# A change to a kernel

A Trainium2 kernel in Tile. Each change is traced through the code before it is run; then its result is given, and at the end why.

## The reference

~~~python
import numpy as np
import jax
import jax.numpy as jnp
def _softmax(x, axis=-1):
    return jax.nn.softmax(x, axis=axis)
def _gelu(x):
    return jax.nn.gelu(x, approximate=True)
def _silu(x):
    return jax.nn.silu(x)
def _sigmoid(x):
    return jax.nn.sigmoid(x)
def _layernorm(x, axis=-1, eps=1e-05):
    m = jnp.mean(x, axis=axis, keepdims=True)
    v = jnp.var(x, axis=axis, keepdims=True)
    return (x - m) / jnp.sqrt(v + eps)
def _scatter_add(tgt, idx, src, axis=0):
    return tgt.at[idx].add(src)
def _segment_sum(src, seg, n):
    return jax.ops.segment_sum(src, seg, n)
kernel_name = 'mk_cond_resid_d2_seqx_r4_6ac99e'
def setup_inputs(seed: int=0):
    np.random.seed(seed)
    _w = jnp.asarray
    def _rec_inputs():
        import jax
        import jax.numpy as jnp
        _rk = jax.random.key(seed)
        x = -0.000125 + 0.9999 * jax.random.normal(jax.random.fold_in(_rk, 1), (16, 256, 256), jnp.float32)
        _lenS = 256 - jax.random.randint(jax.random.fold_in(_rk, 7), (16,), 0, max(1, 256 // 4) + 1, jnp.int32)
        _lenS2 = 256 - jax.random.randint(jax.random.fold_in(_rk, 8), (16,), 0, max(1, 256 // 4) + 1, jnp.int32)
        cond_1024 = jax.random.uniform(jax.random.fold_in(_rk, 11), (16, 256), jnp.float32, 0.0, 0.999927)
        return (x, cond_1024)
    x, cond_1024 = _rec_inputs()
    def _L0_cond_setup():
        import jax, jax.numpy as jnp
        import numpy as np
        DT = 0.001
        key = jax.random.key(seed)
        k1, k2 = jax.random.split(key)
        inputs = jax.random.normal(k1, (16, 512, 256), dtype=jnp.float32)
        initial_state = jax.random.uniform(k2, (16, 256), dtype=jnp.float32)
        return {'inputs': inputs, 'initial_state': initial_state}
    _L0_cond_all = _L0_cond_setup()
    _L0_cond_in = {k: v for k, v in _L0_cond_all.items() if k in ()}
    del _L0_cond_all
    def _L1_cond_setup():
        import jax, jax.numpy as jnp
        import numpy as np
        D, HS, HE, E, K = (256, 512, 256, 8, 2)
        B, T = (4, 256)
        N_SHARED = 1
        key = jax.random.key(seed)
        ks = jax.random.split(key, 9)
        g = lambda k, shape, s: jax.random.normal(k, shape, jnp.float32) * s
        return {'x': g(ks[0], (B, T, D), 1.0), 't_emb': g(ks[1], (B, D), 1.0), 'router_W': g(ks[2], (2 * D, E), 0.01), 'router_bias': jnp.zeros((E,), jnp.float32), 'w1': g(ks[3], (D, HS), 0.02), 'w3': g(ks[4], (D, HS), 0.02), 'w2': g(ks[5], (HS, D), 0.02), 'W1e': g(ks[6], (E, D, HE), 0.02), 'W2e': g(ks[7], (E, HE, D), 0.02)}
    _L1_cond_all = _L1_cond_setup()
    _L1_cond_in = {k: v for k, v in _L1_cond_all.items() if k in ('router_W', 'router_bias', 'w1', 'w3', 'w2', 'W1e', 'W2e')}
    del _L1_cond_all
    return {'x': x, 'cond_1024': cond_1024, 'L1_cond_router_W': _L1_cond_in['router_W'], 'L1_cond_router_bias': _L1_cond_in['router_bias'], 'L1_cond_w1': _L1_cond_in['w1'], 'L1_cond_w3': _L1_cond_in['w3'], 'L1_cond_w2': _L1_cond_in['w2'], 'L1_cond_W1e': _L1_cond_in['W1e'], 'L1_cond_W2e': _L1_cond_in['W2e']}
def reference(x, cond_1024, L1_cond_router_W, L1_cond_router_bias, L1_cond_w1, L1_cond_w3, L1_cond_w2, L1_cond_W1e, L1_cond_W2e):
    import jax
    import jax.numpy as jnp
    def _L0_cond_ref(inputs, initial_state):
        import jax, jax.numpy as jnp
        import numpy as np
        DT = 0.001
        rates = jax.nn.relu(inputs) * DT
        c = initial_state[:, None, :] + jnp.cumsum(rates, axis=1)
        fl = jnp.floor(c)
        prev = jnp.concatenate([jnp.floor(initial_state)[:, None, :], fl[:, :-1, :]], axis=1)
        spikes = fl - prev
        return spikes / DT
    def _L1_cond_ref(x, t_emb, router_W, router_bias, w1, w3, w2, W1e, W2e):
        import jax, jax.numpy as jnp
        import numpy as np
        D, HS, HE, E, K = (256, 512, 256, 8, 2)
        B, T = (4, 256)
        N_SHARED = 1
        Bb, Tt, C = x.shape
        xf = x.reshape(-1, C)
        tf = jnp.broadcast_to(t_emb[:, None, :], (Bb, Tt, C)).reshape(-1, C)
        N = xf.shape[0]
        shared = jax.nn.silu(xf @ w1) * (xf @ w3) @ w2
        s = jax.nn.sigmoid((jnp.concatenate([xf, tf], axis=-1) @ router_W).astype(jnp.float32))
        sel_scores = s + router_bias
        _, topk_idx = jax.lax.top_k(sel_scores, K)
        s_sel = jnp.take_along_axis(s, topk_idx, axis=1)
        denom = s_sel.sum(axis=1, keepdims=True)
        gates = jnp.where(denom > 1e-09, s_sel / (denom + 1e-09), 1.0 / K).astype(x.dtype)
        combine = jnp.zeros((N, E), x.dtype).at[jnp.arange(N)[:, None], topk_idx].add(gates)
        h = jax.nn.gelu(jnp.einsum('nc,ech->enh', xf, W1e), approximate=False)
        y = jnp.einsum('enh,ehc->enc', h, W2e)
        routed = jnp.einsum('ne,enc->nc', combine, y)
        return ((shared + routed) / (N_SHARED + K)).reshape(Bb, Tt, C)
    x = x + _L0_cond_ref(x, cond_1024)
    x = x + _L1_cond_ref(x, cond_1024, L1_cond_router_W, L1_cond_router_bias, L1_cond_w1, L1_cond_w3, L1_cond_w2, L1_cond_W1e, L1_cond_W2e)
    return x
_drawn_inputs = setup_inputs
def setup_inputs(seed=0):
    import zlib
    import numpy as np
    out = dict(_drawn_inputs(seed))
    spreads = {'L1_cond_router_bias': (0.0, 0.646)}
    factors = {'L1_cond_router_W': 5.024, 'L1_cond_W1e': 4.891, 'L1_cond_W2e': 4.037}
    for name, (base, spread) in spreads.items():
        noise = np.random.default_rng([zlib.crc32(name.encode()), seed]).standard_normal(out[name].shape)
        drawn = base * np.exp(spread * noise) if base else spread * noise
        out[name] = jnp.asarray(drawn.astype(out[name].dtype))
    for name, factor in factors.items():
        out[name] = (out[name] * factor).astype(out[name].dtype)
    return out
~~~

## The kernel

This version passes the check below.

~~~python
import itertools
from contextlib import ExitStack
import numpy as np
import concourse.bass as bass
import concourse.tile as tile
from concourse import mybir
from concourse.ap import dram_disjoint_views
from concourse.bass import ts
from concourse.masks import make_identity
from concourse._compat import with_exitstack
F32 = mybir.dt.float32
BF16 = mybir.dt.bfloat16
I32 = mybir.dt.int32
AF = mybir.ActivationFunctionType
ALU = mybir.AluOpType
AX = mybir.AxisListType
PSUM = bass.MemoryType.PSUM
DRAM = bass.MemoryType.DRAM
PE = mybir.EngineType.PE
SP = mybir.EngineType.SP
ACT = mybir.EngineType.Activation
DVE = mybir.EngineType.DVE
DT = 0.001
SPIKE = float(np.float32(1.0) / np.float32(DT))
THIRD = float(np.float32(1.0) / np.float32(3.0))
BIG = 3.0e38
LOWEST = -87.0
P = 128
N = 512
SEG = 16
TOPK = 2
@with_exitstack
def kernel_body(
    ctx: ExitStack,
    tc: tile.TileContext,
    x: bass.AP,
    cond: bass.AP,
    router_w: bass.AP,
    router_b: bass.AP,
    w1: bass.AP,
    w3: bass.AP,
    w2: bass.AP,
    w1e: bass.AP,
    w2e: bass.AP,
    out: bass.AP,
):
    nc = tc.nc
    B, T, D = x.shape
    HS = w1.shape[1]
    E, _, HE = w1e.shape
    NT = B * T
    KD = D // P
    KH = HE // P
    KS = HS // P
    Q = 32
    NQ = P // Q
    NB = N // T
    J = N // P
    G = KD * NB
    NCHUNK = NT // N
    NTT = NT // P
    NSEG = T // SEG
    NBLK = NT * TOPK // P + E - 1
    REGION = NT + P
    EW = KD * HE + KH * D
    AT = 4
    ROW = D + 2
    const = ctx.enter_context(tc.tile_pool(name="const", bufs=1))
    xin = ctx.enter_context(tc.tile_pool(name="xin", bufs=2))
    prep = ctx.enter_context(tc.tile_pool(name="prep", bufs=2))
    tmp = ctx.enter_context(tc.tile_pool(name="tmp", bufs=1))
    rt = ctx.enter_context(tc.tile_pool(name="rt", bufs=2))
    keepp = ctx.enter_context(tc.tile_pool(name="keepp", bufs=NCHUNK))
    hid = ctx.enter_context(tc.tile_pool(name="hid", bufs=2))
    blk = ctx.enter_context(tc.tile_pool(name="blk", bufs=3))
    dram = ctx.enter_context(tc.tile_pool(name="dram", bufs=1, space=DRAM))
    p_h = ctx.enter_context(tc.tile_pool(name="p_h", bufs=3, space=PSUM))
    p_t = ctx.enter_context(tc.tile_pool(name="p_t", bufs=3, space=PSUM))
    p_acc = ctx.enter_context(tc.tile_pool(name="p_acc", bufs=2, space=PSUM))
    xf = x.rearrange("b t d -> (b t) d")
    of = out.rearrange("b t d -> (b t) d")
    xs = dram.tile([E * REGION + P, ROW], F32, name="xs")
    dram2 = ctx.enter_context(tc.tile_pool(name="dram2", bufs=1, space=DRAM))
    ys = dram2.tile([NT * TOPK, D], F32, name="ys")
    NPAIR = NT * TOPK // P
    xs_w = dram_disjoint_views(xs, NPAIR + E + 1)
    ys_w = dram_disjoint_views(ys, NBLK)
    def load_x(i, pieces=1):
        xn = xin.tile([P, J, D], F32, tag="xn", name=f"xn_{i}")
        src = xf[ts(i, N), :].rearrange("(j p) d -> p j d", p=P)
        for h in range(pieces):
            js = ts(h, J // pieces)
            (nc.sync, nc.scalar)[h % 2].dma_start(out=xn[:, js], in_=src[:, js])
        return xn
    xns = {0: load_x(0, 2)}
    cond_n = const.tile([B, D], F32)
    nc.scalar.dma_start(out=cond_n, in_=cond)
    rw = const.tile([P, 2 * KD, 32], F32)
    nc.vector.memset(rw, 0.0)
    nc.scalar.dma_start(
        out=rw[:, :, :E], in_=router_w.rearrange("(k p) e -> p k e", p=P)
    )
    rb = const.tile([P, E], F32)
    nc.scalar.dma_start(out=rb, in_=router_b.partition_broadcast(P))
    w1_sb = const.tile([P, KD, HS], F32)
    w3_sb = const.tile([P, KD, HS], F32)
    w2_sb = const.tile([P, KS, D], F32)
    nc.sync.dma_start(out=w1_sb, in_=w1.rearrange("(k p) h -> p k h", p=P))
    nc.sync.dma_start(out=w3_sb, in_=w3.rearrange("(k p) h -> p k h", p=P))
    xns[1] = load_x(1)
    nc.sync.dma_start(out=w2_sb, in_=w2.rearrange("(s p) d -> p s d", p=P))
    we = const.tile([P, E * EW], F32)
    we_v = we.rearrange("p (e k h) -> p e k h", e=E, h=HE)
    def load_experts(g):
        for k in range(KD):
            nc.sync.dma_start(
                out=we_v[ts(g, Q), :, k],
                in_=w1e[:, (g * KD + k) * Q :][:, :Q, :].rearrange("e f h -> f e h"),
            )
        es = ts(g, 2)
        for k in range(KH):
            nc.sync.dma_start(
                out=we_v[:, es, KD + k], in_=w2e[es, ts(k, P), :].rearrange("e p d -> p e d")
            )
    ident = const.tile([P, P], F32)
    make_identity(nc, ident)
    quad = const.tile([P, NQ], F32)
    nc.vector.tensor_reduce(quad, ident.rearrange("p (g r) -> p g r", r=Q), AX.X, ALU.add)
    spread = const.tile([P, NQ, Q], F32)
    for g in range(NQ):
        nc.gpsimd.tensor_copy(spread[:, g], ident[:, P - Q :])
    spread = spread.rearrange("p g r -> p (g r)")
    keep = const.tile([P, KD * N], F32)
    nc.gpsimd.memset(keep, 1.0)
    nc.gpsimd.memset(keep.rearrange("p (s q) -> p s q", q=SEG)[:, :, 0:1], 0.0)
    order = const.tile([P, J, E], F32)
    region = const.tile([P, J, E], F32)
    for e in range(E):
        nc.gpsimd.memset(order[:, :, e : e + 1], float(E - e))
        nc.gpsimd.memset(region[:, :, e : e + 1], float(e * REGION))
    ones_b = const.tile([P, P], BF16)
    nc.gpsimd.memset(ones_b, 1.0)
    before_b = const.tile([P, P], BF16)
    nc.gpsimd.memset(before_b, 1.0)
    nc.gpsimd.affine_select(
        out=before_b,
        in_=before_b,
        compare_op=ALU.is_gt,
        fill=0.0,
        base=0,
        pattern=[[1, P]],
        channel_multiplier=-1,
    )
    bidx_i = const.tile([P, 1], I32)
    nc.gpsimd.iota(bidx_i, pattern=[[0, 1]], base=0, channel_multiplier=1)
    twice_i = const.tile([P, NTT + 1], I32)
    nc.gpsimd.iota(twice_i[:, :NTT], pattern=[[2 * P, NTT]], base=0, channel_multiplier=2)
    nc.gpsimd.iota(twice_i[:, NTT:], pattern=[[0, 1]], base=NT * TOPK, channel_multiplier=0)
    zero = const.tile([P, ROW], F32)
    nc.gpsimd.memset(zero, 0.0)
    nc.gpsimd.tensor_copy(zero[:, D : D + 1], twice_i[:, NTT:])
    nc.gpsimd.dma_start(out=xs_w[NPAIR + E][E * REGION :, :], in_=zero)
    bidx = const.tile([P, 1], F32)
    counts_b = [const.tile([P, E], BF16, name=f"counts_b{i}") for i in range(2)]
    nc.vector.memset(counts_b[0], 0.0)
    chosen = [const.tile([P, NTT, E], F32, name=f"chosen{q}") for q in range(TOPK)]
    sig = const.tile([P, NTT, E], F32)
    x1s, x1ts = {}, {}
    for i in range(NCHUNK):
        x1ts[i] = keepp.tile([P, J, ROW], F32, tag="x1t", name=f"x1t_{i}")
        nc.gpsimd.tensor_copy(x1ts[i][:, :, D], twice_i[:, ts(i, J)])
    cond_t = const.tile([P, KD, B], F32)
    rc = const.tile([P, NCHUNK], F32)
    def turn_cond():
        pc = p_t.tile([P, KD, B], F32, tag="pt", name="pc")
        for k in range(KD):
            nc.tensor.transpose(pc[:, k, :], cond_n[:, ts(k, P)], ident[:B, :B])
        nc.vector.tensor_copy(cond_t, pc)
    cond_fl = const.tile([P, KD, B], F32)
    def cond_floor():
        whole = const.tile([P, KD, B], I32, name="whole")
        nc.scalar.copy(whole, cond_t)
        nc.vector.tensor_tensor(cond_fl, whole, cond_t, ALU.is_gt)
        nc.vector.tensor_tensor(cond_fl, whole, cond_fl, ALU.subtract)
    def cond_logits():
        cond_v = cond_t.rearrange("p k (i b) -> p k i b", b=NB)
        prc = p_t.tile([P, NCHUNK], F32, tag="pt", name="prc")
        for j in range(J):
            for k in range(KD):
                nc.tensor.matmul(
                    prc[ts(j, 32), :],
                    lhsT=rw[:, KD + k, :],
                    rhs=cond_v[:, k, :, j * P // T],
                    start=(k == 0),
                    stop=(k == KD - 1),
                )
        nc.vector.tensor_copy(rc, prc)
    def elementwise(i, groups):
        xn = xns.pop(i)
        xt = prep.tile([P, KD, N], F32, tag="xt", name=f"xt_{i}")
        rates = tmp.tile([P, NB, KD, T], F32, tag="rates", name=f"rates_{i}")
        for bs in groups:
            whole = len(bs) == NB
            for g in range(KD if whole else 1):
                ks = [g] if whole else range(KD)
                js = range(bs[0] * T // P, (bs[-1] + 1) * T // P)
                cols = slice(js[0] * P, (js[-1] + 1) * P)
                pt = p_t.tile(
                    [P, len(ks), len(js), P], F32, tag="pt", name=f"pt_{i}_{bs[0]}_{g}"
                )
                for k in ks:
                    for j in js:
                        nc.tensor.transpose(
                            pt[:, k - ks[0], j - js[0], :], xn[:, j, ts(k, P)], ident
                        )
                pt = pt.rearrange("p k j n -> p k (j n)")
                sl = slice(ks[0], ks[-1] + 1)
                nc.scalar.activation(
                    rates[:, bs[0] : bs[-1] + 1, sl].rearrange("p b k t -> p k b t"),
                    pt.rearrange("p k (b t) -> p k b t", t=T),
                    AF.Relu,
                    scale=DT,
                )
                nc.scalar.copy(xt[:, sl, cols], pt)
        if i + 2 < NCHUNK:
            xns[i + 2] = load_x(i + 2)
        yield
        def cut(t, bs):
            return t[:, bs[0] : bs[-1] + 1].rearrange("p b k t -> p (b k t)")
        seg = tmp.tile([P, NB, KD, T], F32, tag="tb", name=f"seg_{i}")
        tot = tmp.tile([P, NB, KD, NSEG], F32, tag="tot", name=f"tot_{i}")
        base = tmp.tile([P, NB, KD, NSEG], F32, tag="base", name=f"base_{i}")
        cs = tmp.tile([P, NB, KD, T], F32, tag="ta", name=f"cs_{i}")
        nc.vector.memset(tot[:, :, :, 0:1], 0.0)
        for bs in groups:
            n = len(bs) * KD * T
            seg_c = cut(seg, bs)
            nc.vector.tensor_tensor_scan(
                seg_c, keep[:, :n], cut(rates, bs), 0.0, ALU.mult, ALU.add
            )
            if bs is groups[0]:
                yield
            nc.vector.tensor_copy(
                cut(tot, bs).rearrange("p (g s) -> p g s", s=NSEG)[:, :, 1:],
                seg_c.rearrange("p (g s q) -> p g s q", s=NSEG, q=SEG)[:, :, : NSEG - 1, SEG - 1],
            )
            base_c = cut(base, bs)
            nc.vector.tensor_tensor_scan(
                base_c, keep[:, : n // SEG], cut(tot, bs), 0.0, ALU.mult, ALU.add
            )
            nc.vector.tensor_tensor(
                cut(cs, bs).rearrange("p (s q) -> p s q", q=SEG),
                seg_c.rearrange("p (s q) -> p s q", q=SEG),
                base_c[:, :, None].to_broadcast([P, n // SEG, SEG]),
                ALU.add,
            )
        yield
        ri = tmp.tile([P, NB, KD, T], I32, tag="tc", name=f"ri_{i}")
        for bs in groups:
            for b in bs:
                for k in range(KD):
                    nc.scalar.activation(
                        cs[:, b, k, :],
                        cs[:, b, k, :],
                        AF.Identity,
                        bias=cond_t[:, k, i * NB + b : i * NB + b + 1],
                    )
            nc.scalar.copy(cut(ri, bs), cut(cs, bs))
        yield
        W = T + 1
        fl = tmp.tile([P, NB, KD, W], F32, tag="tb", name=f"fl_{i}")
        nc.vector.tensor_copy(
            fl[:, :, :, 0].rearrange("p b k -> p k b"), cond_fl[:, :, ts(i, NB)]
        )
        x1 = keepp.tile([P, KD, N], F32, tag="x1", name=f"x1_{i}", bufs=6)
        x1s[i] = x1
        for bs in groups:
            up = cut(cs, bs)
            nc.vector.tensor_tensor(up, cut(ri, bs), up, ALU.is_gt)
            f = cut(fl, bs).rearrange("p (g t) -> p g t", t=W)
            nc.vector.tensor_tensor(
                f[:, :, 1:],
                cut(ri, bs).rearrange("p (g t) -> p g t", t=T),
                up.rearrange("p (g t) -> p g t", t=T),
                ALU.subtract,
            )
            if bs is groups[0]:
                yield
            for b in bs:
                f = fl[:, b]
                nc.vector.tensor_tensor(
                    x1[:, :, ts(b, T)], f[:, :, 1:], f[:, :, :T], ALU.subtract
                )
            if bs is groups[0]:
                yield
            for b in bs:
                cols = ts(b, T)
                nc.vector.scalar_tensor_tensor(
                    x1[:, :, cols], x1[:, :, cols], SPIKE, xt[:, :, cols], ALU.mult, ALU.add
                )
        yield
    def route(i):
        x1, x1t = x1s[i], x1ts[i]
        def small(tag, shape=(P, J, E), dt=F32):
            return rt.tile(list(shape), dt, tag=tag, name=f"{tag}_{i}")
        def wide(a):
            return a[:, :, None].to_broadcast([P, J, E])
        pl = p_t.tile([P, P], F32, tag="pt", name=f"pl_{i}")
        for k in range(KD):
            for j in range(J):
                nc.tensor.matmul(
                    pl[ts(j, 32), :],
                    lhsT=rw[:, k, :],
                    rhs=x1[:, k, ts(j, P)],
                    start=(k == 0),
                    stop=(k == KD - 1),
                )
        yield
        lt = small("lt", (P, P))
        nc.vector.tensor_scalar(lt, pl, rc[:, i : i + 1], LOWEST, ALU.add, ALU.max)
        yield
        pn = p_t.tile([P, J, 32], F32, tag="pt", name=f"pn_{i}")
        nc.tensor.transpose(pn.rearrange("p j e -> p (j e)"), lt, ident)
        s = sig[:, ts(i, J), :]
        ex = small("ex")
        nc.scalar.activation(ex, pn[:, :, :E], AF.Exp, scale=-1.0)
        yield
        nc.vector.tensor_scalar(ex, ex, 1.0, None, ALU.add)
        nc.vector.reciprocal(s, ex)
        sel = small("sel")
        nc.vector.tensor_tensor(sel, s, rb[:, None, :].to_broadcast([P, J, E]), ALU.add)
        def first_best(sc, q, key_at):
            best = small(f"best{q}", (P, J))
            nc.vector.tensor_reduce(best, sc, AX.X, ALU.max)
            key = small(f"key{q}")
            nc.vector.tensor_tensor(key, sc, wide(best), ALU.is_equal)
            nc.vector.tensor_tensor(key, key, order, ALU.mult)
            nc.vector.tensor_reduce(key_at, key, AX.X, ALU.max)
            hot = chosen[q][:, ts(i, J), :]
            nc.vector.tensor_tensor(hot, key, wide(key_at), ALU.is_equal)
            return hot
        hots = [first_best(sel, 0, x1t[:, :, D + 1])]
        sel2 = small("sel2")
        nc.vector.scalar_tensor_tensor(sel2, hots[0], -BIG, sel, ALU.mult, ALU.add)
        hots.append(first_best(sel2, 1, small("second", (P, J))))
        hot = small("hot", dt=BF16)
        nc.vector.tensor_tensor(hot, hots[0], hots[1], ALU.add)
        yield
        pr = p_t.tile([P, J, E], F32, tag="pt", name=f"pr_{i}")
        nc.tensor.matmul(pr, lhsT=before_b, rhs=hot, start=True, stop=False)
        for d in range(1, J):
            nc.tensor.matmul(
                pr[:, d:, :], lhsT=ones_b, rhs=hot[:, : J - d, :], start=False, stop=False
            )
        nc.tensor.matmul(
            pr,
            lhsT=ones_b,
            rhs=counts_b[i % 2][:, None, :].to_broadcast([P, J, E]),
            start=False,
            stop=True,
        )
        seen = small("seen", (P, E))
        nc.vector.tensor_reduce(seen, hot.rearrange("p j e -> p e j"), AX.X, ALU.add)
        nc.vector.tensor_tensor(counts_b[(i + 1) % 2], counts_b[i % 2], seen, ALU.add)
        yield
        for h in range(J // 2):
            px = p_t.tile([P, 2, D], F32, tag="pt", name=f"px_{i}_{h}")
            for q in range(2):
                for k in range(KD):
                    nc.tensor.transpose(px[:, q, ts(k, P)], x1[:, k, ts(2 * h + q, P)], ident)
            nc.scalar.copy(x1t[:, ts(h, 2), :D], px)
        yield
        row = small("row")
        nc.vector.tensor_tensor(row, pr, region, ALU.add)
        mine = small("mine", (P, TOPK, J, E))
        at = small("at", (P, TOPK, J))
        for q in range(TOPK):
            nc.vector.tensor_tensor(mine[:, q], row, hots[q], ALU.mult)
        nc.vector.tensor_reduce(at, mine, AX.X, ALU.add)
        at_i = small("at_i", (P, TOPK, J), I32)
        nc.vector.tensor_copy(at_i, at)
        yield
        for j in range(J):
            for q in range(TOPK):
                nc.gpsimd.indirect_dma_start(
                    out=xs_w[(i * J + j) * TOPK + q][:, :],
                    out_offset=bass.IndirectOffsetOnAxis(ap=at_i[:, q, j : j + 1], axis=0),
                    in_=x1t[:, j, :],
                    in_offset=None,
                )
        yield
    hts = {}
    def shared_hidden(i, slices):
        ht = hts[i] = hid.tile([P, KS, N], F32, tag="ht", name=f"hs_{i}")
        x1 = x1s[i]
        for cols in slices:
            n = cols.stop - cols.start
            for u in range(KS):
                ps = []
                for w in (w1_sb, w3_sb):
                    ph = p_h.tile([P, n], F32, tag="ph", name=f"ph_{i}_{u}_{cols.start}_{len(ps)}")
                    for k in range(KD):
                        nc.tensor.matmul(
                            ph,
                            lhsT=w[:, k, ts(u, P)],
                            rhs=x1[:, k, cols],
                            start=(k == 0),
                            stop=(k == KD - 1),
                        )
                    ps.append(ph)
                    yield n / N / 2, len(ps) == 2
                act = hid.tile([P, n], F32, tag="act", name=f"as_{i}_{u}_{cols.start}")
                nc.scalar.activation(act, ps[0], AF.Silu)
                nc.vector.tensor_tensor(ht[:, u, cols], act, ps[1], ALU.mult)
                yield 0, False
    def shared_out(i):
        ht = hts.pop(i)
        wide = 1 if i == NCHUNK - 1 else 2
        for h in range(J // wide):
            pa = p_acc.tile([P, wide, D], F32, tag="acc", name=f"pa_{i}_{h}")
            for q in range(wide):
                for s in range(KS):
                    nc.tensor.matmul(
                        pa[:, q, :],
                        lhsT=ht[:, s, ts(wide * h + q, P)],
                        rhs=w2_sb[:, s, :],
                        start=(s == 0),
                        stop=(s == KS - 1),
                    )
                yield 0.5, q == wide - 1
            bs = x1ts[i][:, ts(h, wide), :D]
            nc.vector.scalar_tensor_tensor(bs, pa, THIRD, bs, ALU.mult, ALU.add)
            part_done(i, h * wide, wide)
            yield 0, False
    done = {t: 0 for t in range(NTT)}
    def part_done(i, j, n):
        for t in range(i * J + j, i * J + j + n):
            done[t] += 1
        if all(done[t] == 2 for t in range(i * J + j, i * J + j + n)):
            eng = nc.sync if i == NCHUNK - 1 else nc.gpsimd
            eng.dma_start(
                out=of[ts(i, N), :].rearrange("(j p) d -> p j d", p=P)[:, j : j + n],
                in_=x1ts[i][:, j : j + n, :D],
            )
    def all_shared():
        for i in range(NCHUNK):
            yield from shared_hidden(i, [slice(0, T), slice(T, N)] if i == 0 else [slice(0, N)])
            if i > 0:
                yield from shared_out(i - 1)
        yield from shared_out(NCHUNK - 1)
    shared = all_shared()
    owed = [False]
    def unit(n=1, whole=True):
        while n > 0:
            got, owed[0] = next(shared)
            n -= got
        if whole and owed[0]:
            _, owed[0] = next(shared)
    ALL = [range(NB)]
    with tc.manual_schedule(engines={PE, ACT, DVE}):
        el = elementwise(0, [[b] for b in range(NB)])
        next(el)
        turn_cond()
        for _ in range(2):
            next(el)
        cond_floor()
        for _ in el:
            pass
        cond_logits()
        unit(1)
        el = elementwise(1, ALL)
        next(el)
    for i in range(1, NCHUNK):
        ro = route(i - 1)
        nxt = elementwise(i + 1, ALL) if i + 1 < NCHUNK else iter(())
        next(ro)
        next(el, None)
        unit()
        next(ro)
        next(el, None)
        next(ro)
        next(el, None)
        next(ro)
        unit()
        next(ro)
        next(el, None)
        next(ro)
        next(nxt, None)
        unit(1 + (i > 3 and i % 3 != 2))
        next(ro)
        next(el, None)
        next(ro)
        next(el, None)
        if 1 <= i <= E // 2:
            load_experts(i - 1)
        el = nxt
    last = ctx.enter_context(ExitStack())
    last.enter_context(tc.manual_schedule(engines={PE, DVE, ACT}))
    nc.vector.tensor_copy(bidx, bidx_i)
    ro = route(NCHUNK - 1)
    next(ro)
    unit(0.5)
    next(ro)
    next(ro)
    next(ro)
    unit(2, whole=False)
    next(ro)
    next(ro)
    pcnt = p_t.tile([P, E], F32, tag="pt", name="pcnt")
    nc.tensor.matmul(pcnt, lhsT=ones_b, rhs=counts_b[NCHUNK % 2], start=True, stop=True)
    next(ro)
    next(ro)
    ends_i = const.tile([P, E], I32)
    nc.vector.tensor_tensor(ends_i, pcnt, region[:, 0, :], ALU.add)
    FITS = "made on the chip from counts that add up to the number of rows"
    for e in range(E):
        end = nc.values_load(
            ends_i[0:1, e : e + 1],
            engines=[SP],
            min_val=e * REGION,
            max_val=e * REGION + NT,
            skip_runtime_bounds_check_because=FITS,
        )
        nc.sync.dma_start(out=xs_w[NPAIR + e][bass.ds(end, P), :], in_=zero)
    nblk_i = const.tile([P, E], I32)
    nc.vector.tensor_scalar(nblk_i, pcnt, float(P - 1), None, ALU.add)
    nc.vector.tensor_scalar(nblk_i, nblk_i, 7, None, ALU.arith_shift_right)
    nblk = const.tile([P, E], F32)
    nc.vector.tensor_copy(nblk, nblk_i)
    ends = const.tile([P, E], F32)
    nc.vector.tensor_tensor_scan(ends, keep[:, 1 : E + 1], nblk, 0.0, ALU.mult, ALU.add)
    past = const.tile([P, E], F32)
    nc.vector.tensor_scalar(past, ends, bidx, None, ALU.is_le)
    which = const.tile([P, 1], F32)
    nc.vector.tensor_reduce(which, past, AX.X, ALU.add)
    nc.vector.tensor_tensor(past, past, nblk, ALU.mult)
    first = const.tile([P, 1], F32)
    nc.vector.tensor_reduce(first, past, AX.X, ALU.add)
    nc.vector.tensor_tensor(first, bidx, first, ALU.subtract)
    nc.vector.tensor_scalar(first, first, float(P), None, ALU.mult)
    table_f = const.tile([P, 2], F32)
    nc.vector.scalar_tensor_tensor(
        table_f[:, 0:1], which, float(REGION), first, ALU.mult, ALU.add
    )
    nc.vector.tensor_scalar(table_f[:, 0:1], table_f[:, 0:1], float(E * REGION), None, ALU.min)
    nc.vector.tensor_scalar(table_f[:, 1:2], which, float(E - 1), float(EW), ALU.min, ALU.mult)
    table = const.tile([P, 2], I32)
    nc.vector.tensor_copy(table, table_f)
    diag = const.tile([P, P], BF16)
    nc.vector.tensor_scalar(which, which, -1.0, float(E), ALU.mult, ALU.add)
    nc.vector.tensor_scalar(diag, ident, which, None, ALU.mult)
    unit(2.5)
    pcode = p_t.tile([P, NBLK], F32, tag="pt", name="pcode")
    nc.tensor.matmul(pcode, lhsT=ones_b, rhs=diag[:, :NBLK], start=True, stop=True)
    code = const.tile([P, NBLK], F32)
    nc.vector.tensor_copy(code, pcode)
    unit(3)
    block, groups = {}, {}
    to = const.tile([P, NBLK], I32)
    def load_block(b):
        row = nc.values_load(
            table[b : b + 1, 0:1],
            engines=[SP, ACT],
            min_val=0,
            max_val=E * REGION,
            skip_runtime_bounds_check_because=FITS,
        )
        if b % AT == 0:
            groups[b // AT] = blk.tile(
                [P, AT, NQ, KD * Q + ROW - D], F32, tag="xb", name=f"xb_{b // AT}"
            )
        xb = groups[b // AT][:, b % AT]
        rows = xs[bass.ds(row, P), :].rearrange("(g r) f -> r g f", r=Q)
        for q in range(NQ):
            n = KD * Q if q < NQ - 1 else KD * Q + ROW - D
            (nc.sync if q < NQ - 1 else nc.scalar).dma_start(
                out=xb[ts(q, Q), :, :n], in_=rows[:, :, q * KD * Q :][:, :, :n]
            )
        block[b] = {"xb": xb}
    def load_w(b):
        off = nc.values_load(
            table[b : b + 1, 1:2],
            engines=[DVE],
            min_val=0,
            max_val=(E - 1) * EW,
            skip_runtime_bounds_check_because=FITS,
        )
        w = blk.tile([P, KD * HE], F32, tag="w1e", name=f"w1e_{b}")
        nc.vector.tensor_copy(w, we[:, bass.ds(off, KD * HE)])
        block[b]["w"] = w.rearrange("p (k h) -> p k h", k=KD)
    def turn_x(b):
        xt = blk.tile([P, NQ, KD, Q], F32, tag="xbt", name=f"xbt_{b}")
        nc.vector.transpose(
            xt.rearrange("p g k r -> p g (k r)"), block[b].pop("xb")[:, :, : KD * Q]
        )
        block[b]["xt"] = xt
    def places(g):
        bs = slice(g * AT, min((g + 1) * AT, NBLK))
        n = bs.stop - bs.start
        pm = p_t.tile([P, AT, NQ, ROW - D], F32, tag="pt", name=f"pm_{g}")
        last = slice(P - Q, P)
        nc.tensor.matmul(
            pm[:, :n],
            lhsT=spread[last],
            rhs=groups.pop(g)[last, :n, :, KD * Q :],
            start=True,
            stop=True,
        )
        at = blk.tile([P, AT, NQ], F32, tag="at", name=f"at_{g}", bufs=2)
        at = at[:, :n]
        shape = [P, n, NQ]
        nc.vector.tensor_tensor(
            at, pm[:, :n, :, 1], code[:, bs][:, :, None].to_broadcast(shape), ALU.is_equal
        )
        nc.vector.tensor_tensor(at, at, pm[:, :n, :, 0], ALU.add)
        nc.vector.tensor_tensor(at, at, quad[:, None, :].to_broadcast(shape), ALU.mult)
        with nc.allow_low_precision(reason="one whole number and zeros are added"):
            nc.vector.tensor_reduce(to[:, bs], at, AX.X, ALU.add)
    def up(b):
        w, xt = block[b].pop("w"), block[b].pop("xt")
        ph = p_h.tile([P, KH, P], F32, tag="ph", name=f"phe_{b}")
        for m in range(KH):
            for k in range(KD):
                nc.tensor.matmul(
                    ph[:, m, :].rearrange("p (g r) -> p g r", r=Q),
                    lhsT=w[:, k, ts(m, P)],
                    rhs=xt[:, :, k, :],
                    start=(k == 0),
                    stop=(k == KD - 1),
                )
        ht = blk.tile([P, KH, P], F32, tag="ht", name=f"hbt_{b}")
        nc.scalar.activation(ht, ph, AF.Gelu)
        block[b]["ht"] = ht
    def down(b):
        ht = block[b].pop("ht")
        off = nc.values_load(
            table[b : b + 1, 1:2],
            engines=[PE],
            min_val=0,
            max_val=(E - 1) * EW,
            skip_runtime_bounds_check_because=FITS,
        )
        py = p_acc.tile([P, D], F32, tag="acc", name=f"py_{b}")
        for k in range(KH):
            nc.tensor.matmul(
                py,
                lhsT=ht[:, k, :],
                rhs=we[:, bass.ds(off + KD * HE + k * D, D)],
                start=(k == 0),
                stop=(k == KH - 1),
            )
        yb = blk.tile([P, D], F32, tag="yb", name=f"yb_{b}", bufs=4)
        nc.scalar.copy(yb, py)
        nc.gpsimd.indirect_dma_start(
            out=ys_w[b][:, :],
            out_offset=bass.IndirectOffsetOnAxis(ap=to[:, b : b + 1], axis=0),
            in_=yb,
            in_offset=None,
            bounds_check=NT * TOPK - 1,
            oob_is_err=False,
        )
        del block[b]
    gates = const.tile([P, TOPK, NTT], F32)
    def make_gates():
        for q in range(TOPK):
            nc.vector.tensor_tensor(chosen[q], sig, chosen[q], ALU.mult)
            nc.vector.tensor_reduce(gates[:, q, :], chosen[q], AX.X, ALU.add)
            yield
        den = const.tile([P, NTT], F32, name="den")
        nc.vector.tensor_tensor(den, gates[:, 0, :], gates[:, 1, :], ALU.add)
        ok = const.tile([P, NTT], F32, name="ok")
        nc.vector.tensor_scalar(ok, den, 1e-9, None, ALU.is_gt)
        nc.vector.tensor_scalar(den, den, 1e-9, None, ALU.add)
        nc.vector.reciprocal(den, den)
        nc.vector.tensor_tensor(den, den, ok, ALU.mult)
        nc.vector.tensor_scalar(ok, ok, -0.5, 0.5, ALU.mult, ALU.add)
        yield
        for q in range(TOPK):
            nc.vector.tensor_tensor(gates[:, q, :], gates[:, q, :], den, ALU.mult)
            nc.vector.tensor_tensor(gates[:, q, :], gates[:, q, :], ok, ALU.add)
        nc.vector.tensor_scalar(gates, gates, THIRD, None, ALU.mult)
        yield
    AHEAD = 6
    gating = make_gates()
    for b in range(AHEAD):
        load_block(b)
    load_w(0)
    for b in range(NBLK + 2):
        if b < NBLK:
            turn_x(b)
        if b == 0:
            unit(1)
        if b + 1 < NBLK:
            load_w(b + 1)
        if b % AT == 1 and b < NBLK:
            places(b // AT)
        if 0 <= b - 1 < NBLK:
            up(b - 1)
        if 0 <= b - 2 < NBLK:
            down(b - 2)
        if b + AHEAD < NBLK:
            load_block(b + AHEAD)
        if b >= 8:
            next(gating, None)
    last.close()
    ycs = {}
    BACK = ("rates", "ta", "tb", "tc")
    LAST = NCHUNK - 1
    pairs = [
        (i, h) for i in [*range(LAST - 2), LAST, LAST - 2, LAST - 1] for h in range(J // 2)
    ]
    def fetch(n):
        if n < len(pairs):
            i, h = pairs[n]
            yc = tmp.tile([P, 2, TOPK, D], F32, tag=BACK[n % len(BACK)], name=f"yc_{i}_{h}")
            rows = ys[ts(i * (J // 2) + h, 2 * P * TOPK), :]
            nc.sync.dma_start(out=yc, in_=rows.rearrange("(j p q) d -> p j q d", p=P, q=TOPK))
            ycs[n] = yc
    def combine():
        for n in range(len(BACK)):
            fetch(n)
        for n, (i, h) in enumerate(pairs):
            yc = ycs.pop(n)
            for j in range(2):
                t = i * J + 2 * h + j
                bs = x1ts[i][:, 2 * h + j, :D]
                for q in range(TOPK):
                    nc.vector.scalar_tensor_tensor(
                        bs,
                        yc[:, j, TOPK - 1 - q, :],
                        gates[:, q, t : t + 1],
                        bs,
                        ALU.mult,
                        ALU.add,
                    )
            part_done(i, 2 * h, 2)
            fetch(n + len(BACK))
            yield
    unit(2)
    comb = combine()
    for n in itertools.count():
        try:
            unit()
        except StopIteration:
            break
        next(comb, None)
        if n % 4 == 3:
            next(comb, None)
    for _ in comb:
        pass
_INS = [
    "x",
    "cond_1024",
    "L1_cond_router_W",
    "L1_cond_router_bias",
    "L1_cond_w1",
    "L1_cond_w3",
    "L1_cond_w2",
    "L1_cond_W1e",
    "L1_cond_W2e",
]
def kernel(**inputs):
    import concourse.bacc as _bacc
    import concourse.tile as _tile
    from concourse.bass_utils import run_bass_kernel_spmd as _run
    nc = _bacc.Bacc("TRN2", target_bir_lowering=False, num_devices=1)
    arrays, args = {}, []
    for name in _INS:
        a = np.ascontiguousarray(inputs[name])
        arrays[f"in_{name}_dram"] = a
        args.append(
            nc.dram_tensor(
                f"in_{name}_dram", a.shape, mybir.dt.from_np(a.dtype), kind="ExternalInput"
            ).ap()
        )
    args.append(
        nc.dram_tensor("out_0_dram", inputs["x"].shape, F32, kind="ExternalOutput").ap()
    )
    with _tile.TileContext(nc) as tc:
        kernel_body(tc, *args)
    r = _run(nc, [arrays], core_ids=[0])
    return r.results[0]["out_0_dram"]
~~~

## The check

Each version is built for the chip and then run in the instruction-level simulator with its race detector on. The run must end, and the outputs must be finite and agree with the reference within bounds. A version can fail by a data race, a semaphore race, a deadlock, NaN or inf, wrong values, a read of memory that it has not written, or a refusal by the build. The simulator fills memory that was never written with NaN and refuses most reads of bytes that still belong to an earlier tile. Tile gives a tile its slot at its first write; tiles of one tag take their slots in the order in which the code first writes them, while other ready work may be reordered; a deadlock over slots is found when the kernel is built. The race detector takes semaphore waits and drains, with what follows from them, as order. Queue order serves between TensorE's matmuls and transposes, except in the row-tile case below; on another engine it does not order a compute instruction's write after an earlier compute instruction's read, whatever the distance. It also counts as data races, when nothing orders them, two engines on one PSUM bank and 32-partition quadrant, reads included; two matmuls from different row tiles of one tiling mode into one bank and quadrant; and two Pool instructions in which different Q7 cores both read or both write the same 16 partitions, the cores being counted from each operand's start partition. A wait on an engine's compute instruction covers its earlier compute instructions. Most reads of SBUF or PSUM bytes last written under another tensor's name are refused, padding included.

## Change 1, to the kernel above

~~~diff
--- before.py
+++ after.py
@@ -557,12 +557,13 @@
     unit(3)
     block, groups = {}, {}
     to = const.tile([P, NBLK], I32)
+    xs_flat = xs.rearrange("r f -> (r f)")
     def load_block(b):
         row = nc.values_load(
             table[b : b + 1, 0:1],
             engines=[SP, ACT],
             min_val=0,
-            max_val=E * REGION,
+            max_val=E * REGION * ROW,
             skip_runtime_bounds_check_because=FITS,
         )
         if b % AT == 0:
@@ -570,7 +571,7 @@
                 [P, AT, NQ, KD * Q + ROW - D], F32, tag="xb", name=f"xb_{b // AT}"
             )
         xb = groups[b // AT][:, b % AT]
-        rows = xs[bass.ds(row, P), :].rearrange("(g r) f -> r g f", r=Q)
+        rows = xs_flat[bass.ds(row, P * ROW)].rearrange("(g r f) -> r g f", r=Q, f=ROW)
         for q in range(NQ):
             n = KD * Q if q < NQ - 1 else KD * Q + ROW - D
             (nc.sync if q < NQ - 1 else nc.scalar).dma_start(
~~~

### Trace

1. Hunks, in order.
   - Hunk 1 adds `xs_flat = xs.rearrange("r f -> (r f)")`, a one-dimensional view of DRAM tile `xs`. It also widens the declared range of `row` in `load_block` to `E * REGION * ROW`.
   - Hunk 2 replaces `xs[bass.ds(row, P), :]` by `xs_flat[bass.ds(row, P * ROW)]`, rearranged as `"(g r f) -> r g f"` with f=ROW. It touches the sources of the four loads per block into tag `xb`. No PSUM bank, SBUF tag, semaphore or SBUF shape is altered.

2. Sizes. B=16, T=256, D=256, so NT=4096, NCHUNK=8, E=8, REGION=4096+128=4224, ROW=258 and NBLK=64+7=71. `xs` is [33920, 258], or 8751360 elements. Is the declared maximum legal? 33792*258=8718336, plus P*ROW=33024, gives 8751360. The window ends exactly at the tensor's end, so the new bound fits.

3. Does the new shape match the old one? The flat window of 33024 elements splits as g=4, r=32, f=258, and gives [32, 4, 258]. Slices `[:, :, q*64:][:, :, :n]` with n=64, or 66 for q=3, stay the same. The destination `xb[ts(q, Q), :, :n]` is unchanged. Shapes and contiguous runs agree.

4. In what unit is `row`? It is read from `table[b : b + 1, 0:1]`. Its writers are `table_f[:, 0:1] = which * float(REGION) + first`, with `first` multiplied by `float(P)`, then a `min` with `float(E * REGION)`, then the copy into `table`. The diff touches none of them. The value is a row number from 0 to 33792, with no factor of ROW. The new slice steps one element per unit. The old slice stepped 258 elements.

5. Trips, assuming expert 0 has several blocks.
   - b=0: row=0, so element 0. The data is right.
   - b=1: row=128, so the window starts at element 128 instead of 33024. It is block 0's text shifted by half a row.
   - Middle, first block of expert 1: row=4224. 4224 = 16*258+96, so it starts at row 16, column 96, still inside expert 0's region.
   - Last blocks, past every expert: row=33792, which is row 130, column 252. The window ends near row 259.

   A start 128*m is aligned only if 129 divides m, which for ordinary counts is block 0 alone.

6. Are those `xs` bytes written? Expert 0's rows reach its count, and 128 zero rows follow. A count of about 131 or more covers row 259. An average of 1024 makes this likely, though the drawn counts are not printed. The reads stay inside the tensor.

7. What do columns D and D+1 hold now? For b=1 the first misread row's column 256 is flat element 384, which is row 1, column 126, an activation. `places` compares the activation in column 257 with `code`, which almost never matches. It adds the activation in column 256 and stores the sum in I32 `to`. Most such numbers are near 0, a few are near 1000, and about half are negative. They should have been 2*token or 2*token+1, or at least NT*TOPK for padding.

8. What does this do to `ys`? `down(b)` scatters `yb` to rows `to[:, b]`, with `bounds_check=NT * TOPK - 1`. The correct 8192 destinations need every real row's own number. Block 0 supplies at most 128 of them. The other blocks repeat a handful of rows around 0 and 1000. Thus thousands of `ys` rows are never written, and no memset of `ys` exists.

9. Who reads `ys`? `fetch` loads `ys[ts(i * (J // 2) + h, 256 * TOPK), :]`, and the pairs together cover all 8192 rows. Unwritten rows carry the NaN fill. If `fetch`'s load of them were let through, `combine` would multiply them by gates and add into `x1ts`, and `part_done` would send that to the output. Finite gates do not remove NaN.

10. Ordering. Are the repeated rows a race? The views `ys_w[b]` promise disjoint writes, which is now broken, and the Trainium skill's DMA page says a scatter needs unique indices and that completion of one DMA is not ordered against another by its queue. A race report is possible. Whether the detector resolves scatter addresses is not shown. A negative index might also be refused as out of bounds, and the printed lines do not settle that either.

11. The tracked reads of `xs` keep the same parent tensor, and the declared range still covers it, so the wait on earlier scatters should remain.

12. Weighing. The fault certain on every schedule is the missing factor ROW in `row`. It corrupts activations and destinations, and leaves most of `ys` unwritten, so NaN is forecast to reach the output. A refusal of the unwritten or negative access, or a race on repeated rows, ranks below it; merely finite wrong values are unlikely.

Verdict before the run: it produces NaN or inf (chance of passing: 2 in 100).

### Result

The version produced NaN or inf.

~~~text
NonfiniteError: xs_90 has 3136 nan elements, 38.28125%
~~~

## Trying a fix

Step 4 found this fault: `row` lacks the factor ROW. The 8192 elements implied by 3136 and 38.28125% match one [32, 4, 64] load of `xs`; 3136 is 49*64. Likely a shifted window reached unwritten rows of expert 0, step 6's gap. Column 0 of `table` must count elements.

~~~diff
--- before.py
+++ after.py
@@ -543,5 +543,7 @@
         table_f[:, 0:1], which, float(REGION), first, ALU.mult, ALU.add
     )
-    nc.vector.tensor_scalar(table_f[:, 0:1], table_f[:, 0:1], float(E * REGION), None, ALU.min)
+    nc.vector.tensor_scalar(
+        table_f[:, 0:1], table_f[:, 0:1], float(E * REGION), float(ROW), ALU.min, ALU.mult
+    )
     nc.vector.tensor_scalar(table_f[:, 1:2], which, float(E - 1), float(EW), ALU.min, ALU.mult)
     table = const.tile([P, 2], I32)
~~~

The clamp still acts on rows, then the product gives the element offset. Its largest value, 33792*258=8718336, lies below 2^24, so fp32 and the copy to I32 keep it exact, and it equals the declared maximum. Only `load_block` reads column 0. The windows become the original rows, with the same shapes and runs. The remaining risk is how the flat view's dependencies on the scatters and zero rows are tracked, which this failure may have hidden. Chance of passing: 92 in 100.

The patched version passed the check.

The run confirms that column 0 of `table`, scaled by ROW after the clamp, makes the flat view fetch the right windows and that the ordering the check follows holds; the patched version was not run on a chip. The patch cures the fault and gives up nothing of the change. Column 1 already counts elements through `float(EW)`, so it needs no mending. That the message came from expert 0's gap was marked likely; the pass alone does not show it, but the code does: without the factor no window goes past row 258, and expert 0's region runs to row 4223.

## Why change 1 failed

A runtime offset counts units of the axis that is sliced; a declared maximum scales nothing. Before the change `xs[bass.ds(row, P), :]` sliced the row axis, so the access pattern supplied the 258 elements per row and a row number was the right value. The code settles the chip: the same unscaled addresses would fetch wrong activations and destination numbers there. That is real harm, with or without NaN.

The trace in hindsight. Step 4 decided it.

Step 6 leaned on a guess. "An average of 1024 makes this likely" does not hold for expert 0: 49 unwritten rows in one window put its count at 82 or less, since the latest start of a q < 3 slice lies in row 131. Step 12 is false in "leaves most of `ys` unwritten, so NaN is forecast to reach the output" as the route: the message names `xs_90`, at the source load.

Step 5 assumed "expert 0 has several blocks"; at most 82 rows make one block at most, so b=1 does not start at row=128, and step 7's example for b=1 falls with it.

Steps 8 to 10, on `ys` destinations, repeated rows and negative indices, are not tested by the message, which stops at a load of `xs`. The patched version reads the right destination numbers and has none of those faults. Its pass agrees with step 11 on the tracked reads of the flat view.

To carry over. When a two-dimensional slice with a runtime index is flattened, check that the loaded value was rescaled to elements, not only its declared maximum; then compare the misaddressed window with the rows actually written, without assuming even expert counts.
